# A change to a kernel

A Trainium2 kernel in raw Bass. Each change is traced through the code before it is run; then its result is given, and at the end why.

## The inputs

From the reference program:

~~~python
kernel_name = 'mk_pixart_resid_d1_seqx_r4_8a3e2f'
~~~

The reference program's inputs, by name, type and shape:

~~~text
x: float32 [8, 256, 512]
ctx_2048: float32 [8, 256, 512]
itok_B_779_1933: int32 [8]
L0_ffn_up_w: float32 [64, 128, 512]
L0_ffn_down_w: float32 [64, 512, 128]
L0_ffn_up_scale: float32 [64, 128]
L0_ffn_down_scale: float32 [64, 512]
L0_ffn_output_scale: float32 [64]
L0_ffn_norm_weight: float32 [512]
~~~

## The kernel

This version passes the check below. Parts that the changes do not touch are left out, as marked.

~~~python
import math
from contextlib import ExitStack
import concourse.bass as bass
from concourse import mybir
F32 = mybir.dt.float32
F16 = mybir.dt.float16
BF16 = mybir.dt.bfloat16
I32 = mybir.dt.int32
U32 = mybir.dt.uint32
ALU = mybir.AluOpType
ACT = mybir.ActivationFunctionType
AX = mybir.AxisListType
ABSMAX = bass.bass_isa.ReduceOp.absmax
P = 128
B, C, L = 8, 256, 512
HD = 32
HEADS = B * C // HD
GROUPS = B * C // P
GH = P // HD
KC = L // P
EXPERTS, HID = 64, 128
CLUSTERS = 8
BLK = 32
BLOCKS = 128
TOKENS = GROUPS * P
TILES = BLOCKS * BLK // P
TB = P // BLK
CH = 1024
NUP = EXPERTS * HID * KC // CH
# ... lines 30 to 38 left out
YROW = L + 4
C_ID, C_TRI, C_ROWP, C_SELP = 0, 128, 256, 384
C_E64, C_CL64, C_ONES, C_A32, C_SELA, C_TOK, C_P, C_CL8, C_END = 512, 576, 640, 768, 800, 832, 848, 849, 857
def constants():
# ... lines 43 to 48 left out
    c[:, C_SELP:C_SELP + P] = p % TB == r // BLK
    c[:, C_E64:C_E64 + EXPERTS] = np.arange(EXPERTS)
    c[:, C_CL64:C_CL64 + EXPERTS] = np.arange(EXPERTS) // CLUSTERS
    c[:, C_ONES:C_ONES + P] = 1
    c[:, C_A32:C_A32 + TILES] = np.arange(TILES)
    c[:, C_SELA:C_SELA + TILES] = p // TB == np.arange(TILES)[None, :]
    c[:, C_TOK:C_TOK + GROUPS] = p + P * np.arange(GROUPS)[None, :] + 1
    c[:, C_P:C_P + 1] = p
    c[:, C_CL8:C_CL8 + CLUSTERS] = np.arange(CLUSTERS)
    return c
def build(nc, x, ctx_k, ctx_v, klen, up_h, dn_h, us_h, ds_h, os_h, w_h, cst_h, out,
          split_d, ytab, sctab):
    stack = ExitStack()
    with stack:
        def sb(name, shape, dt):
            return stack.enter_context(nc.sbuf_tensor(name, shape, dt))
        def sem(name):
            return stack.enter_context(nc.semaphore(name))
        w_up = sb("w_up", [P, KC, EXPERTS, HID], BF16)
        w_dn = sb("w_dn", [P, EXPERTS, L], BF16)
        ident16 = sb("ident16", [P, P], F16)
        sums_h = sb("sums_h", [P, KC * EXPERTS], F32)
# ... lines 71 to 73 left out
        wn = sb("wn", [P, KC], F32)
        arena = sb("arena", [P, ARENA], F32)
        used = [0, 0]
        def carve(phase, words):
            a = used[phase]
            used[phase] += words
            assert used[phase] <= ARENA, used
            return arena[:, a:a + words]
        stage = carve(0, 2 * CH).rearrange("p (s n) -> p s n", s=2)
        pt = carve(0, 2 * KC * L).rearrange("p (s c q) -> p s c q", s=2, c=KC)
        qst = carve(0, 2 * GH * L // 2).bitcast(F16).rearrange("p (g j q) -> p g j q", g=2, j=GH)
        kst = carve(0, 2 * GH * L // 2).bitcast(F16).rearrange("p (g j q) -> p g j q", g=2, j=GH)
        vt = carve(0, 2 * KC * 2 * 7 * HD).rearrange("p (g c k n) -> p g c k n", g=2, c=KC, k=2)
# ... lines 87 to 94 left out
        mx = sb("mx", [P, 2, KC], F32)
        mhl = sb("mhl", [P, 2, KC, 2], F16)
# ... lines 97 to 101 left out
        sm2 = sb("sm2", [P, 16], F32)
        kpow = sb("kpow", [P, 4], F32)
        halves = sb("halves", [P, 2], F32)
        lnk = sb("lnk", [P, B], F32)
        klen_i = sb("klen_i", [P, B], I32)
        cst = carve(1, C_END)
        ident = cst[:, C_ID:C_ID + P]
        rows = carve(1, 4 * YROW).rearrange("p (s n) -> p s n", s=4)
        sigw = carve(1, KC * (EXPERTS + CLUSTERS)).rearrange("p (c e) -> p c e", c=KC)
        csum = carve(1, KC * CLUSTERS).rearrange("p (c e) -> p c e", c=KC)
        ds_sb = carve(1, L)
        os_sb = carve(1, 1)
        scale_sb = carve(1, L)
# ... lines 115 to 125 stand in the diff
        ends = carve(1, P)
        ended = carve(1, P // 2).bitcast(F16)
        slot_i = carve(1, 3 * GROUPS).bitcast(I32).rearrange("p (k g) -> p k g", k=3)
        slot_p = carve(1, GROUPS * P // 2).bitcast(F16).rearrange("p (g n) -> p g n", g=GROUPS)
        slot_a = carve(1, GROUPS * TILES // 2).bitcast(F16).rearrange("p (g n) -> p g n", g=GROUPS)
        tri16 = carve(1, P // 2).bitcast(F16)
        ones16 = carve(1, P // 2).bitcast(F16)
        absent = carve(1, TILES)
        token_of = carve(1, TILES).bitcast(I32)
        expert_of = carve(1, BLOCKS).bitcast(I32)
# ... lines 136 to 141 stand in the diff
        scl = carve(1, 2 * L).rearrange("p (s n) -> p s n", s=2)
        base = carve(1, 2 * L).rearrange("p (s n) -> p s n", s=2)
        res = carve(1, 4 * L).rearrange("p (s n) -> p s n", s=4)
        work = [res.rearrange("p s n -> p (s n)")[:, k * GROUPS * EXPERTS:(k + 1) * GROUPS * EXPERTS]
                .rearrange("p (g e) -> p g e", g=GROUPS) for k in range(2)]
        live = carve(1, P)
        us_of = carve(1, BLOCKS)
        sq_ps = stack.enter_context(nc.psum_tensor("sq_ps", [P, 2, L], F32))
        pv_ps = stack.enter_context(nc.psum_tensor("pv_ps", [P, L], F32))
        mt_ps = stack.enter_context(nc.psum_tensor("mt_ps", [P, L], F32))
        st_ps = stack.enter_context(nc.psum_tensor("st_ps", [P, 4, L], F32))
        banks = [sq_ps[:, 0, :], sq_ps[:, 1, :], pv_ps[:, :], mt_ps[:, :]]
        const_in = sem("const_in")
# ... lines 155 to 187 left out
        moments2_ready = sem("moments2_ready")
        ln2_step = sem("ln2_step")
        y_done = sem("y_done")
        y_out = sem("y_out")
        w_in = [sem("w_in0"), sem("w_in1")]
        sign_done = sem("sign_done")
        sums_done = sem("sums_done")
        scale_in = sem("scale_in")
        mags_ready = sem("mags_ready")
        mags_all = sem("mags_all")
        ffn_step = sem("ffn_step")
        sig_tiles = sem("sig_tiles")
        csum_ready = sem("csum_ready")
# ... lines 201 to 207 stand in the diff
        score_copied = sem("score_copied")
        onehot_ready = sem("onehot_ready")
        rank_done = sem("rank_done")
        count_done = sem("count_done")
        nblk_ready = sem("nblk_ready")
        start_done = sem("start_done")
        ended_ready = sem("ended_ready")
        expert_done = sem("expert_done")
        expert_ready = sem("expert_ready")
        slots_ready = sem("slots_ready")
        list_done = sem("list_done")
        list_ready = sem("list_ready")
        clean = sem("clean")
# ... lines 221 to 223 left out
        slot_t = sem("slot_t")
        xhi_ready = sem("xhi_ready")
        xlo_ready = sem("xlo_ready")
        up_done = sem("up_done")
        live_ready = sem("live_ready")
        us_done = sem("us_done")
        hid_ready = sem("hid_ready")
        hhi_ready = sem("hhi_ready")
        hlo_ready = sem("hlo_ready")
        down_done = sem("down_done")
        scl_in = [sem("scl_in0"), sem("scl_in1")]
        base_ready = sem("base_ready")
        prod_ready = sem("prod_ready")
# ... lines 237 to 242 stand in the diff
        class Head:
            def __init__(self, i, jj):
                self.n, self.j, self.slot = 8 * i + jj, jj % GH, jj % 2
                self.g, self.par = 2 * i + jj // GH, jj // GH % 2
                self.pair = 4 * i + jj // 2
                self.exists = not isinstance(i, int) or 0 <= self.n < HEADS
        def settle(eng):
            eng.sem_inc(settled[eng.engine], 1)
        def ok(g):
            return not isinstance(g, int) or 0 <= g < GROUPS
        def bodies(eng, body, last=1):
            body(0)
# ... lines 255 to 263 left out
        def _(sp):
            sp.dma_start(ident_in, cst_h[:, C_ID:C_ID + P]).then_inc(const_in, 16)
            sp.dma_start(klen_i[:, :], bass.AP(klen.tensor, 0, [[0, P], [1, B]])).then_inc(const_in, 16)
            sp.dma_start(us[0:EXPERTS, :], us_h).then_inc(const_in, 16)
            sp.dma_start(wn[:, :], w_h).then_inc(const_in, 16)
            def load_in(g):
# ... lines 270 to 272 left out
                sp.dma_start(xin, x[bass.ds(g, 1)].rearrange("a p q -> (a p) q")).then_inc(xk_in, 16)
                sp.dma_start(kin, ctx_k[bass.ds(g, 1)].rearrange("a p q -> (a p) q")).then_inc(xk_in, 16)
            def put_parts(g):
# ... lines 276 to 278 left out
                sp.dma_start(split_d[bass.ds(g, 1)].rearrange("a p s q -> (a p) s q"), parts)\
                    .then_inc(split_out, 16)
            def load_stacks(g, par):
# ... lines 282 to 284 left out
                if not isinstance(g, int):
# ... lines 286 to 289 left out
                src = split_d[bass.ds(g, 1)].rearrange("a (j d) s q -> d (a j) s q", j=GH)
                for r, (sq, sk) in enumerate(((0, 2), (0, 3), (1, 2))):
                    rows = slice(r * HD, (r + 1) * HD)
                    sp.dma_start(qst[rows, par], src[:, :, sq]).then_inc(stack_in, 16)
                    sp.dma_start(kst[rows, par], src[:, :, sk]).then_inc(stack_in, 16)
            def load_v(g, par):
# ... lines 296 to 298 left out
                for e in range(2):
                    sp.dma_start(
                        vt[:, par, :, :, e * 4 * HD:(e * 4 + 1) * HD].rearrange("p c k n -> p (c k) n"),
                        ctx_v[bass.ds(g, 1), e].rearrange("a p c n -> (a p) c n")).then_inc(v_in, 16)
            def load_res(g, par):
                wait(sp, x2_done, g - 1)
                sp.dma_start(xres[:, par], x[bass.ds(g, 1)].rearrange("a p q -> (a p) q"))\
                    .then_inc(xres_in, 16)
            def put_y(g):
# ... lines 308 to 310 left out
                sp.dma_start(ytab[bass.ds(g, 1)].rearrange("a p q -> (a p) q"), ytile)\
# ... lines 312 to 334 left out
        def _(pe):
            def scores_q(h, half):
# ... lines 337 to 341 left out
                for t in range(2):
                    q = (2 * half + t) * P
                    mm = pe.matmul(sq_ps[:, t, :], qst[0:96, h.par, h.j, q:q + P],
                                   kst[0:96, h.par, h.j, :], start=True, stop=True)
                mm.then_inc(sq_done, 1)
            def max_rows(h):
# ... lines 348 to 351 left out
                for t in range(KC):
                    mm = pe.matmul(mt_ps[96:98, t * P:(t + 1) * P], mhl[:, h.slot, t, :], ident16[:, :],
                                   start=True, stop=True)
                mm.then_inc(mrow_done, 1)
            def scores_k(h, half):
                wait(pe, mrow_copied, h.n + 1)
                wait(pe, exp_done, 2 * h.n - 1 + half)
                for c in (2 * half, 2 * half + 1):
                    mm = pe.matmul(st_ps[:, c, :], kst[0:98, h.par, h.j, c * P:(c + 1) * P],
                                   qst[0:98, h.par, h.j, :], start=True, stop=True)
                mm.then_inc(st_done, 1)
            def values(h, half):
# ... lines 364 to 367 left out
                if half == 0 and h.slot == 0:
                    wait(pe, att_evac, h.pair)
                wait(pe, exp_done, 2 * h.n + 1 + half)
                e = h.slot
                for c in (2 * half, 2 * half + 1):
                    mm = pe.matmul(pv_ps[:, :], vt[:, h.par, c, h.j // 2, 3 * HD * e:3 * HD * e + P],
                                   pt[:, h.slot, c, :], start=(e == 0 and c == 0),
                                   stop=(e == 1 and c == KC - 1))
                if half == 1:
                    mm.then_inc(pv_done, 1)
# ... lines 378 to 395 left out
        def _(act):
            def load_w(h):
# ... lines 398 to 400 left out
                act.dma_start(stage[:, h.slot], (up_h, dn_h)[h.slot][bass.ds(h.pair, 1)]
                              .rearrange("a p n -> (a p) n")).then_inc(w_in[h.slot], 16)
# ... lines 403 to 418 left out
            def exps(h, half):
# ... lines 420 to 422 left out
                act.activation(pt[:, h.slot, 2 * half:2 * half + 2, :], st_ps[:, 2 * half:2 * half + 2, :],
                               ACT.Exp, scale=expscale[:, bass.ds(h.g, 1)]).then_inc(exp_done, 1)
            def evacuate(h):
                if not h.exists:
                    return
                rows = slice(64 * (h.j // 2), 64 * (h.j // 2) + 64)
# ... lines 429 to 431 left out
                act.activation(rden[rows, h.par], pv_ps[64:128, :], ACT.Copy)
                act.activation(att[rows, h.par], pv_ps[0:64, :], ACT.Copy).then_inc(att_evac, 1)
            def signs(h):
                wait(act, w_in[h.slot], 16 * h.pair + 16)
                dst = (w_up[:, :, :, :].rearrange("p c e h -> p (c e h)"),
                       w_dn[:, :, :].rearrange("p e n -> p (e n)"))[h.slot]
                act.activation(dst[:, bass.ds(h.pair * CH, CH)], stage[:, h.slot], ACT.Sign)\
# ... lines 439 to 448 left out
            def body(i):
                for jj in range(2 * GH):
                    h = Head(i, jj)
                    if h.slot == 1:
# ... lines 453 to 466 left out
        def _(dve):
# ... lines 468 to 473 left out
            dve.tensor_scalar(lnk[:, :], lnk[:, :], ATT_SCALE / (Q_SCALE * K_SCALE), None, ALU.mult)\
                .then_inc(setup_dve, 1)
            def prep_stats(g):
# ... lines 477 to 481 left out
                dve.tensor_reduce(small[:, 0:1], kin, AX.X, ALU.max, apply_absolute_value=True)\
# ... lines 483 to 487 left out
            def prep_kpow(g, b):
# ... lines 489 to 497 left out
                dve.tensor_scalar(kpow[:, 2:3].bitcast(I32), kpow[:, 1:2].bitcast(I32), -1.0,
                                  float(0x7F000000 + (12 << 23)), ALU.mult, ALU.add)\
                    .then_inc(kpow_step, 1)
                wait(dve, setup_dve, 2)
                dve.tensor_tensor(expscale[:, bass.ds(g, 1)], kpow[:, 1:2], lnk[:, bass.ds(b, 1)],
                                  ALU.mult).then_inc(kpow_step, 1)
            def prep_k(g):
# ... lines 505 to 508 left out
                dve.tensor_scalar(parts[:, 2], kin, kpow[:, 2:3], None, ALU.mult).then_inc(hi_ready, 1)
                wait(dve, hi_ready, 2 * g + 1)
                dve.scalar_tensor_tensor(parts[:, 3], kin, kpow[:, 2:3], parts[:, 2], ALU.mult,
# ... lines 512 to 519 left out
            def reduce_scores(h, half):
# ... lines 521 to 525 left out
                dve.tensor_reduce(mx[:, h.slot, 2 * half:2 * half + 2], sq_ps[:, :, :], AX.X,
                                  ALU.max, negate=True).then_inc(max_done, 1)
            def split_maxima(h):
# ... lines 529 to 532 left out
                dve.tensor_scalar(mhl[:, h.slot, :, 0], mx[:, h.slot, :], 1.0 / K_SCALE, None, ALU.mult)\
                    .then_inc(mhi_done, 1)
                wait(dve, mhi_done, h.n + 1)
                dve.scalar_tensor_tensor(mhl[:, h.slot, :, 1], mx[:, h.slot, :], 1.0 / K_SCALE,
                                         mhl[:, h.slot, :, 0], ALU.mult, ALU.subtract)\
                    .then_inc(mneg_done, 1)
            def invert(g, par, q):
# ... lines 540 to 544 left out
                cols = slice(q * P, (q + 1) * P)
                dve.reciprocal(rden[:, par, cols], rden[:, par, cols]).then_inc(rden_done, 1)
# ... lines 547 to 555 left out
            def sum_signs(h):
# ... lines 557 to 560 left out
                src = w_up[:, :, :, :].rearrange("p c e h -> p (c e h)")
                dve.tensor_reduce(sums_h[:, bass.ds(8 * k, 8)],
                                  src[:, bass.ds(k * CH, CH)].rearrange("p (e h) -> p e h", h=HID),
                                  AX.X, ALU.add).then_inc(sums_done, 1)
# ... lines 565 to 595 left out
            for q in range(KC):
# ... lines 597 to 599 left out
        def _(pool):
# ... lines 601 to 609 left out
            def ln1(g):
# ... lines 611 to 618 left out
                pool.tensor_scalar(sml[:, 0:1], mv[:, 1:2], LN_EPS, None, ALU.add).then_inc(ln1_step, 1)
# ... lines 620 to 623 left out
                pool.tensor_scalar(sml[:, 2:3], sml[:, 1:2], Q_SCALE, None, ALU.mult).then_inc(ln1_step, 1)
                wait(pool, ln1_step, s + 3)
                pool.tensor_tensor(sml[:, 4:5], mv[:, 0:1], sml[:, 2:3], ALU.mult).then_inc(ln1_step, 1)
                wait(pool, ln1_step, s + 4)
                settle(pool)
                pool.tensor_scalar(sml[:, 3:4], sml[:, 4:5], -1.0, None, ALU.mult).then_inc(ln1_step, 1)
            def residual(g, par):
                if not ok(g):
                    return
                wait(pool, rden_done, KC * g + KC)
                pool.tensor_tensor(att[:, par], att[:, par], rden[:, par], ALU.mult).then_inc(ratio_done, 1)
                wait(pool, ratio_done, g + 1)
                wait(pool, xres_in, 16 * g + 16)
                pool.tensor_tensor(att[:, par], att[:, par], xres[:, par], ALU.add).then_inc(x2_done, 1)
            def ln2(g):
# ... lines 639 to 641 left out
                def step(ins):
                    steps[0] += 1
                    ins.then_inc(ln2_step, 1)
                    wait(pool, ln2_step, LN2_STEPS * g + steps[0])
                    settle(pool)
# ... lines 647 to 650 left out
                step(pool.tensor_scalar(c[0], mv2[:, 1:2], LN_EPS, None, ALU.add))
                step(pool.tensor_tensor(c[1], c[0], halves[:, 0:1], ALU.pow))
                step(pool.tensor_tensor(c[2], c[0], halves[:, 1:2], ALU.pow))
                step(pool.tensor_tensor(c[3], c[1], c[1], ALU.mult))
                step(pool.tensor_tensor(c[3], c[3], mv2[:, 1:2], ALU.mult))
                step(pool.tensor_scalar(c[3], c[3], RMS_EPS, None, ALU.add))
                step(pool.tensor_tensor(c[4], c[3], halves[:, 0:1], ALU.pow))
                step(pool.tensor_tensor(c[5], c[3], halves[:, 1:2], ALU.pow))
                step(pool.tensor_tensor(c[6], c[1], c[4], ALU.mult))
                step(pool.tensor_tensor(c[8], c[6], mv2[:, 0:1], ALU.mult))
                step(pool.tensor_scalar(c[7], c[8], -1.0, None, ALU.mult))
                wait(pool, y_out, 16 * g)
                settle(pool)
                step(pool.tensor_scalar(ytile[:, L:L + 1], c[2], 1.0, c[5], ALU.add, ALU.mult))
# ... lines 665 to 678 left out
        def passes(eng, body, n, first=1, last=1):
            for i in range(first):
                body(i)
            with eng.Fori(first, n - last) as i:
                body(i)
            for i in range(n - last, n):
                body(i)
        class Tile:
            def __init__(self, i, jj, count=TILES, per_pass=4):
                self.n, self.par, self.slot = per_pass * i + jj, jj % 2, jj % per_pass
                self.turn = per_pass // 2 * i + jj // 2
                self.slot_turn = i + jj // per_pass
                self.exists = not isinstance(i, int) or 0 <= self.n < count
        def registers(eng, name):
            return [[eng.alloc_register(f"{name}{par}{b}") for b in range(TB)] for par in range(2)]
        def load_experts(eng, regs, tile):
            settle(eng)
            eng.load(regs[tile.par], expert_of[0:1, bass.ds(TB * tile.n, TB)])
        def expert(eng, regs, tile, b):
            return eng.snap(regs[tile.par][b], min_val=0, max_val=EXPERTS - 1)
        @block.sync
        def _(sp):
            sp.dma_start(cst, cst_h).then_inc(cst_in, 16)
            sp.dma_start(ds_sb[0:EXPERTS], ds_h).then_inc(scale_in, 16)
            sp.dma_start(os_sb[0:EXPERTS], os_h).then_inc(scale_in, 16)
            sp_regs = registers(sp, "sp_expert")
            def load_rows(tile):
# ... lines 706 to 714 stand in the diff
                load_experts(sp, sp_regs, tile)
                for b in range(TB):
                    e = expert(sp, sp_regs, tile, b)
# ... lines 718 to 729 stand in the diff
            sp.wait_ge(expert_ready, 1)
            passes(sp, body_scales, TILES // 4)
# ... lines 732 to 747 stand in the diff
                wait(pe, xt_ready, g + 1)
                wait(pe, score_copied, g - 1)
                for c in range(KC):
                    mm = pe.matmul(banks[par][:, 0:EXPERTS + CLUSTERS], xt[:, par, c], sigw[:, c],
# ... lines 752 to 766 stand in the diff
                               start=(g == 0), stop=(g == GROUPS - 1))
            mm.then_inc(count_done, 1)
            for half in range(2):
                cols = slice(half * L, (half + 1) * L)
                pe.matmul(st_ps[:, half, :], tri16, flat[:, cols], start=True, stop=True)
                mm = pe.matmul(st_ps[:, 2 + half, :], ones16, flat[:, cols], start=True, stop=True)
            mm.then_inc(rank_done, 1)
            pe.wait_ge(nblk_ready, 1)
            pe.matmul(banks[0][:, 0:EXPERTS], nblk[0:EXPERTS], tri16[0:EXPERTS, 0:EXPERTS],
                      start=True, stop=True)
            pe.matmul(banks[1][0:EXPERTS, 0:P], tri16[0:EXPERTS, 0:EXPERTS], nblk[0:EXPERTS],
                      start=True, stop=True).then_inc(start_done, 1)
            pe.wait_ge(ended_ready, 1)
            pe.matmul(banks[3][:, 0:BLOCKS], ones16[0:EXPERTS], ended[0:EXPERTS],
                      start=True, stop=True).then_inc(expert_done, 1)
            pe.wait_ge(live_ready, 1)
            pe.matmul(banks[1][:, 0:BLOCKS], us[0:EXPERTS], live[0:EXPERTS],
                      start=True, stop=True).then_inc(us_done, 1)
            pe.wait_ge(slots_ready, 1)
            for g in range(GROUPS):
                mm = pe.matmul(banks[2][:, 0:TILES], slot_p[:, g], slot_a[:, g],
                               start=(g == 0), stop=(g == GROUPS - 1))
            mm.then_inc(list_done, 1)
            def turn_slots(tile):
# ... lines 791 to 793 left out
                wait(pe, gathered[tile.slot], 16 * tile.slot_turn + 16)
                wait(pe, xlo_ready, t - 1)
                for c in range(KC):
                    mm = pe.transpose(t_ps[par][:, c, :], rows[:, tile.slot, c * P:(c + 1) * P], ident)
                mm.then_inc(slot_t, 1)
            def up(tile):
                t, par = tile.n, tile.par
                wait(pe, xlo_ready, t + 1)
                wait(pe, hid_ready, t - 1)
                load_experts(pe, pe_regs, tile)
                for b in range(TB):
                    e = expert(pe, pe_regs, tile, b)
# ... lines 806 to 814 stand in the diff
                    return
                t, par = tile.n, tile.par
                wait(pe, hlo_ready, t + 1)
                wait(pe, prod_ready, t - 1)
                for b in range(TB):
                    e = expert(pe, pe_regs, tile, b)
                    w = w_dn[:, bass.ds(e, 1), :].rearrange("p a n -> p (a n)")
                    for k in range(2):
                        mm = pe.matmul(banks[par], hz[:, par, k, b * P:(b + 1) * P], w,
                                       start=(b == 0 and k == 0), stop=(b == TB - 1 and k == 1))
                mm.then_inc(down_done, 1)
            def body_slots(i):
                for k in range(4):
                    turn_slots(Tile(i, k + 1))
                    up(Tile(i, k))
                    down(Tile(i, k - 1))
            pe.wait_ge(expert_ready, 1)
            turn_slots(Tile(0, 0))
            passes(pe, body_slots, TILES // 4)
            down(Tile(TILES // 4 - 1, 3))
        @block.scalar
        def _(act):
            sums = sums_h[:, :].rearrange("p (c e) -> p c e", c=KC)
            act.activation(sigw[:, :, 0:EXPERTS], sums, ACT.Sign).then_inc(sig_tiles, 1)
            act.wait_ge(csum_ready, 1)
            act.activation(sigw[:, :, EXPERTS:], csum[:, :, :], ACT.Sign).then_inc(sig_clusters, 1)
            def copy_xt(tile):
                if not tile.exists:
                    return
                g, par = tile.n, tile.par
                wait(act, tok_t, g + 1)
                wait(act, score_done, g - 1)
# ... lines 847 to 855 stand in the diff
                t, par = tile.n, tile.par
                wait(act, slot_t, t + 1)
                wait(act, up_done, t - 1)
                for c in range(KC):
                    ins = act.activation(xhl[:, par, 0, c], st_ps[:, par, c * P:(c + 1) * P], ACT.Copy,
                                         scale=wn[:, c:c + 1])
                ins.then_inc(xhi_ready, 1)
            def residual(tile):
                t, par = tile.n, tile.par
                wait(act, gathered[tile.slot], 16 * tile.slot_turn + 16)
                wait(act, res_ready, t - 1)
                act.activation(base[:, par], rows[:, tile.slot, 0:L], ACT.Identity,
                               bias=rows[:, tile.slot, L + 1:L + 2], scale=rows[:, tile.slot, L:L + 1])\
                    .then_inc(base_ready, 1)
            def body_slots(i):
                for k in range(4):
                    split_high(Tile(i, k + 1))
                    residual(Tile(i, k))
            split_high(Tile(0, 0))
            passes(act, body_slots, TILES // 4)
        @block.vector
        def _(dve):
            n = [0]
            def step(ins):
                n[0] += 1
                ins.then_inc(ffn_step, 1)
                dve.wait_ge(ffn_step, n[0])
            sigs = sigw[:, :, :]
            dve.tensor_reduce(mags[:, 0:1], wn[:, :], AX.X, ALU.max, apply_absolute_value=True)\
                .then_inc(mags_ready, 1)
            step(dve.memset(mags[:, 1:2], 0.0))
            dve.tensor_reduce(mags[0:EXPERTS, 1:2], us[0:EXPERTS], AX.X, ALU.max,
# ... lines 888 to 890 left out
            dve.tensor_reduce(csum[:, :, :], sigs[:, :, 0:EXPERTS].rearrange(
                "p c (a b) -> p c a b", b=EXPERTS // CLUSTERS), AX.X, ALU.add).then_inc(csum_ready, 1)
# ... lines 893 to 896 left out
            step(dve.tensor_scalar(powers[:, 4:6].bitcast(I32), powers[:, 2:4].bitcast(I32), -1.0,
                                   float(0x7F000000), ALU.mult, ALU.add))
            step(dve.tensor_scalar(wn[:, :], wn[:, :], powers[:, 4:5], X_SCALE, ALU.mult, ALU.mult))
            step(dve.tensor_scalar(us[0:EXPERTS], us[0:EXPERTS], powers[0:EXPERTS, 5:6], H_SCALE / X_SCALE,
                                   ALU.mult, ALU.mult))
            dve.wait_ge(sig_clusters, 1)
            dve.tensor_tensor(sigs, sigs, wn[:, :].unsqueeze(2).to_broadcast(
                [P, KC, EXPERTS + CLUSTERS]), ALU.mult).then_inc(sig_ready, 1)
            step(dve.tensor_scalar(powers[:, 0:1], powers[:, 2:3], powers[:, 3:4], 1.0 / H_SCALE,
                                   ALU.mult, ALU.mult))
            dve.wait_ge(scale_in, 32)
            dve.tensor_scalar(scale_sb[0:EXPERTS], ds_sb[0:EXPERTS], os_sb[0:EXPERTS, 0:1],
                              powers[0:EXPERTS, 0:1], ALU.mult, ALU.mult).then_inc(sctab_ready, 1)
            dve.wait_ge(cst_in, 16)
            dve.tensor_copy(tri16, cst[:, C_TRI:C_TRI + P])
            dve.memset(ones16, 1.0)
# ... lines 913 to 947 stand in the diff
            step(dve.tensor_scalar(counts_i[0:EXPERTS], counts_i[0:EXPERTS], int(math.log2(BLK)), None,
                                   ALU.arith_shift_right))
            dve.tensor_copy(nblk[0:EXPERTS], counts_i[0:EXPERTS]).then_inc(nblk_ready, 1)
            dve.wait_ge(start_done, 1)
            step(dve.tensor_scalar(before[:, 0, :], banks[0][:, 0:EXPERTS], float(BLK), None, ALU.mult))
            dve.wait_ge(nblk_ready, 1)
            step(dve.tensor_tensor(ends[0:EXPERTS], banks[1][0:EXPERTS, 0:P], nblk[0:EXPERTS], ALU.add))
            block_no = cst[0:EXPERTS, C_ROWP:C_ROWP + P]
            step(dve.tensor_tensor(ended[0:EXPERTS], ends[0:EXPERTS], block_no, ALU.is_le))
            dve.tensor_tensor(live[0:EXPERTS], banks[1][0:EXPERTS, 0:P], block_no, ALU.is_le)\
                .then_inc(ended_ready, 1)
            dve.wait_ge(ended_ready, 1)
            dve.tensor_tensor(live[0:EXPERTS], live[0:EXPERTS], ended[0:EXPERTS], ALU.subtract)\
                .then_inc(live_ready, 1)
            dve.wait_ge(rank_done, 1)
            for g in range(1, GROUPS):
                k = g - 1
                step(dve.tensor_tensor(before[:, g, :], before[:, k, :],
                                       st_ps[:, 2 + k // 8, (k % 8) * EXPERTS:(k % 8 + 1) * EXPERTS],
                                       ALU.add))
            dve.wait_ge(expert_done, 1)
            dve.tensor_scalar(expert_of, banks[3][:, 0:BLOCKS], float(EXPERTS - 1), None, ALU.min)\
                .then_inc(expert_ready, 1)
            dve.wait_ge(us_done, 1)
            step(dve.tensor_copy(us_of, banks[1][:, 0:BLOCKS]))
# ... lines 973 to 980 stand in the diff
            step(dve.tensor_copy(lo_f, slot_i[:, 1]))
            step(dve.tensor_copy(hi_f, slot_i[:, 2]))
            step(dve.tensor_tensor(slot_p, per_expert(C_ROWP, P), per_tile(lo_f, P), ALU.is_equal))
            step(dve.tensor_tensor(slot_a, per_expert(C_A32, TILES), per_tile(hi_f, TILES),
                                   ALU.is_equal))
            dve.tensor_tensor(slot_a, slot_a, per_tile(cst[:, C_TOK:C_TOK + GROUPS], TILES), ALU.mult)\
                .then_inc(slots_ready, 1)
            dve.wait_ge(list_done, 1)
            step(dve.tensor_scalar(absent, banks[2][:, 0:TILES], 0.5, 1e6, ALU.is_lt, ALU.mult))
            dve.scalar_tensor_tensor(token_of, banks[2][:, 0:TILES], -1.0, absent, ALU.add, ALU.add)\
                .then_inc(list_ready, 1)
            def split_low(tile):
                if not tile.exists:
                    return
                t, par = tile.n, tile.par
                wait(dve, xhi_ready, t + 1)
                for c in range(KC):
                    ins = dve.scalar_tensor_tensor(xhl[:, par, 1, c], st_ps[:, par, c * P:(c + 1) * P],
                                                   wn[:, c:c + 1], xhl[:, par, 0, c], ALU.mult,
                                                   ALU.subtract)
                ins.then_inc(xlo_ready, 1)
            def hidden(tile):
# ... lines 1003 to 1015 stand in the diff
                wait(dve, hhi_ready, t + 1)
                dve.scalar_tensor_tensor(low, src, 0.0, high, ALU.max, ALU.subtract)\
                    .then_inc(hlo_ready, 1)
            def scaled(tile):
                if not tile.exists:
                    return
                t, par = tile.n, tile.par
                wait(dve, down_done, t + 1)
                wait(dve, scl_in[par], 16 * TB * (tile.turn + 1))
                wait(dve, scattered[tile.slot], 16 * tile.slot_turn)
                dve.tensor_tensor(res[:, tile.slot], banks[par], scl[:, par], ALU.mult)\
                    .then_inc(prod_ready, 1)
                wait(dve, prod_ready, t + 1)
                wait(dve, base_ready, t + 1)
                dve.tensor_tensor(res[:, tile.slot], res[:, tile.slot], base[:, par], ALU.add)\
                    .then_inc(res_ready, 1)
            def body_slots(i):
                for k in range(4):
# ... lines 1034 to 1040 stand in the diff
            scaled(Tile(TILES // 4 - 1, 3))
        @block.gpsimd
# ... lines 1043 to 1052 stand in the diff
                    return
                t, k = tile.n, tile.slot
                wait(pool, slot_t, t - 3)
                wait(pool, base_ready, t - 3)
                settle(pool)
                pool.tensor_copy(gidx[:, k:k + 1], token_of[:, bass.ds(t, 1)]).then_inc(gidx_ready, 1)
                wait(pool, gidx_ready, t + 1)
                settle(pool)
                pool.indirect_dma_start(
                    rows[:, k], None, ytab.rearrange("g p n -> (g p) n"),
                    bass.IndirectOffsetOnAxis(ap=gidx[:, k:k + 1], axis=0),
                    bounds_check=TOKENS - 1, oob_is_err=False).then_inc(gathered[k], 16)
            def finish(tile):
                if not tile.exists:
                    return
                t, k = tile.n, tile.slot
                wait(pool, scattered[k], 16 * tile.slot_turn)
                settle(pool)
                pool.tensor_copy(sidx[:, k:k + 1], token_of[:, bass.ds(t, 1)]).then_inc(sidx_ready, 1)
# ... lines 1072 to 1074 left out
                pool.indirect_dma_start(
                    out, bass.IndirectOffsetOnAxis(ap=sidx[:, k:k + 1], axis=0),
                    res[:, k], None, bounds_check=TOKENS - 1, oob_is_err=False)\
                    .then_inc(scattered[k], 16)
            def body_slots(i):
                for k in range(4):
                    gather(Tile(i, k + 3))
                    finish(Tile(i, k - 1))
            pool.wait_ge(list_ready, 1)
            for k in range(3):
                gather(Tile(0, k))
            passes(pool, body_slots, TILES // 4, first=2, last=1)
            finish(Tile(TILES // 4 - 1, 3))
# ... lines 1088 to 1090 left out
def lay_out(i):
# ... lines 1092 to 1095 left out
    return {
        "x": a["x"].reshape(GROUPS, P, L),
        "ctx_k": ctx.reshape(GROUPS, P, L),
        "ctx_v": ctx.reshape(GROUPS, 2, 2, HD, KC, P).transpose(0, 2, 5, 4, 1, 3).reshape(
            GROUPS, 2, P, KC * 2, HD),
        "klen": a["itok_B_779_1933"],
        "up_h": up.reshape(8, 8, HID, KC, P).transpose(3, 0, 4, 1, 2).reshape(NUP, P, CH),
# ... lines 1103 to 1106 left out
        "w_h": a["L0_ffn_norm_weight"].reshape(KC, P).T,
        "cst_h": constants(),
    }
def kernel(**inputs):
# ... lines 1111 to 1122 left out
    split_d = nc.dram_tensor("split_d", (GROUPS, P, 4, L), F16, kind="Internal").ap()
    ytab = nc.dram_tensor("ytab", (GROUPS, P, YROW), F32, kind="Internal").ap()
    sctab = nc.dram_tensor("sctab", (EXPERTS, L), F32, kind="Internal").ap()
    build(nc, *args, out, split_d, ytab, sctab)
    res = run_bass_kernel_spmd(nc, [arrays], core_ids=[0])
    return res.results[0]["out_0"].reshape(B, C, L)
~~~

## The check

Each version is built for the chip and then run in the instruction-level simulator with its race detector on. The run must end, and the outputs must be finite and agree with the reference within bounds. A version can fail by a data race, a semaphore race, a deadlock, NaN or inf, wrong values, a read of memory that it has not written, or a refusal by the build. The simulator fills memory that was never written with NaN and refuses most reads of bytes that still belong to an earlier tile.

## Change 1, to the kernel above

~~~diff
--- before.py
+++ after.py
@@ -115,11 +115,13 @@
         mags = carve(1, 4)
         powers = carve(1, 6)
         xt = carve(1, 2 * L).rearrange("p (s c n) -> p s c n", s=2, c=KC)
-        score = carve(1, GROUPS * (EXPERTS + CLUSTERS)).rearrange("p (g e) -> p g e", g=GROUPS)
-        ckey = carve(1, GROUPS * CLUSTERS).rearrange("p (g e) -> p g e", g=GROUPS)
+        score = carve(1, 4 * (EXPERTS + CLUSTERS)).rearrange("p (g e) -> p g e", g=4)
+        near = carve(1, 8 * EXPERTS).rearrange("p (k g e) -> p k g e", k=2, g=4)
+        ckey = carve(1, 4 * CLUSTERS).rearrange("p (g e) -> p g e", g=4)
         before = carve(1, GROUPS * EXPERTS).rearrange("p (g e) -> p g e", g=GROUPS)
         onehot = carve(1, GROUPS * EXPERTS // 2).bitcast(F16).rearrange("p (g e) -> p g e", g=GROUPS)
-        pick = [carve(1, GROUPS) for _ in range(6)]
+        pick = [carve(1, 4) for _ in range(4)]
+        slot_f, lo_f, hi_f = [carve(1, GROUPS) for _ in range(3)]
         counts = carve(1, P)
         counts_i = carve(1, P).bitcast(I32)
         nblk = carve(1, P // 2).bitcast(F16)
@@ -136,6 +138,7 @@
         gidx = carve(1, 4).bitcast(I32)
         sidx = carve(1, 4).bitcast(I32)
         xhl = carve(1, 2 * L).bitcast(F16).rearrange("p (s h c n) -> p s h c n", s=2, h=2, c=KC)
+        hparts = carve(1, 4 * P).rearrange("p (s b n) -> p s b n", s=2, b=TB)
         hid = carve(1, 2 * P).rearrange("p (s n) -> p s n", s=2)
         DIAG = TB * (P + BLK)
         hz = carve(1, 2 * DIAG).bitcast(F16).rearrange("p (s h n) -> p s h n", s=2, h=2)
@@ -201,7 +204,7 @@
         sig_clusters = sem("sig_clusters")
         sig_ready = sem("sig_ready")
         sctab_ready = sem("sctab_ready")
-        row_in = [sem("row_in0"), sem("row_in1")]
+        row_in = [sem(f"row_in{k}") for k in range(4)]
         tok_t = sem("tok_t")
         xt_ready = sem("xt_ready")
         score_done = sem("score_done")
@@ -237,6 +240,8 @@
         res_ready = sem("res_ready")
         scattered = [sem(f"scattered{k}") for k in range(4)]
         cst_in = sem("cst_in")
+        routed = sem("routed")
+        hsum_ready = sem("hsum_ready")
         def wait(eng, s, v):
             if not (isinstance(v, int) and v <= 0):
                 eng.wait_ge(s, v)
@@ -706,9 +711,9 @@
                 if not tile.exists:
                     return
                 g, par = tile.n, tile.par
-                wait(sp, tok_t, g - 1)
-                sp.dma_start(rows[:, par], ytab[bass.ds(g, 1)].rearrange("a p q -> (a p) q"))\
-                    .then_inc(row_in[par], 16)
+                wait(sp, tok_t, g - 3)
+                sp.dma_start(rows[:, tile.slot], ytab[bass.ds(g, 1)].rearrange("a p q -> (a p) q"))\
+                    .then_inc(row_in[tile.slot], 16)
             def load_scales(tile):
                 t, par = tile.n, tile.par
                 wait(sp, prod_ready, t - 1)
@@ -718,12 +723,12 @@
                     sp.dma_start(scl[b * BLK:(b + 1) * BLK, par],
                                  sctab[bass.ds(e, 1), :].broadcast_to([BLK, L])).then_inc(scl_in[par], 16)
             def body_rows(i):
-                for par in range(2):
-                    load_rows(Tile(i, par, GROUPS, 2))
+                for k in range(4):
+                    load_rows(Tile(i, k, GROUPS))
             def body_scales(i):
                 for k in range(4):
                     load_scales(Tile(i, k))
-            passes(sp, body_rows, GROUPS // 2)
+            passes(sp, body_rows, GROUPS // 4)
             sp.wait_ge(sctab_ready, 1)
             sp.dma_start(sctab, scale_sb[0:EXPERTS]).then_inc(sctab_out, 16)
             sp.wait_ge(sctab_out, 16)
@@ -732,16 +737,16 @@
         @block.tensor
         def _(pe):
             t_ps = [st_ps[:, k, :].rearrange("p (c n) -> p c n", c=KC) for k in range(2)]
-            h_ps = [st_ps[:, k, 0:P] for k in (2, 3)]
+            h_ps = [st_ps[:, k, 0:2 * P].rearrange("p (b k n) -> p b k n", b=TB, k=2) for k in (2, 3)]
             pe_regs = registers(pe, "pe_expert")
             def turn_rows(tile):
                 if not tile.exists:
                     return
                 g, par = tile.n, tile.par
-                wait(pe, row_in[par], 16 * tile.turn + 16)
+                wait(pe, row_in[tile.slot], 16 * tile.slot_turn + 16)
                 wait(pe, xt_ready, g - 1)
                 for c in range(KC):
-                    mm = pe.transpose(t_ps[par][:, c, :], rows[:, par, c * P:(c + 1) * P], ident)
+                    mm = pe.transpose(t_ps[par][:, c, :], rows[:, tile.slot, c * P:(c + 1) * P], ident)
                 mm.then_inc(tok_t, 1)
             def scores(tile):
                 g, par = tile.n, tile.par
@@ -752,15 +757,15 @@
                                    start=(c == 0), stop=(c == KC - 1))
                 mm.then_inc(score_done, 1)
             def body_scores(i):
-                for par in range(2):
-                    turn_rows(Tile(i, par + 1, GROUPS, 2))
-                    if par == 0 and isinstance(i, int) and i == 0:
+                for k in range(4):
+                    turn_rows(Tile(i, k + 1, GROUPS))
+                    if k == 0 and isinstance(i, int) and i == 0:
                         pe.wait_ge(sig_ready, 1)
-                    scores(Tile(i, par, GROUPS, 2))
+                    scores(Tile(i, k, GROUPS))
             pe.wait_ge(cst_in, 16)
-            turn_rows(Tile(0, 0, GROUPS, 2))
-            passes(pe, body_scores, GROUPS // 2)
-            pe.wait_ge(onehot_ready, 1)
+            turn_rows(Tile(0, 0, GROUPS))
+            passes(pe, body_scores, GROUPS // 4)
+            pe.wait_ge(onehot_ready, GROUPS // 4)
             flat = onehot[:, :, :].rearrange("p g e -> p (g e)")
             for g in range(GROUPS):
                 mm = pe.matmul(banks[2][0:EXPERTS, 0:P], onehot[:, g, :], ones16,
@@ -806,9 +811,8 @@
                     cols = slice(b * BLK, (b + 1) * BLK)
                     for c in range(KC):
                         w = w_up[:, c, bass.ds(e, 1), :].rearrange("p a h -> p (a h)")
-                        for k in range(2):
-                            mm = pe.matmul(h_ps[par][:, cols], w, xhl[:, par, k, c, cols],
-                                           start=(c == 0 and k == 0), stop=(c == KC - 1 and k == 1))
+                        mm = pe.matmul(h_ps[par][:, b], w, xhl[:, par, :, c, cols],
+                                       start=(c == 0), stop=(c == KC - 1))
                 mm.then_inc(up_done, 1)
             def down(tile):
                 if not tile.exists:
@@ -847,9 +851,9 @@
                 act.activation(xt[:, par].rearrange("p c n -> p (c n)"), st_ps[:, par, :], ACT.Copy)\
                     .then_inc(xt_ready, 1)
             def body_rows(i):
-                for par in range(2):
-                    copy_xt(Tile(i, par, GROUPS, 2))
-            passes(act, body_rows, GROUPS // 2)
+                for k in range(4):
+                    copy_xt(Tile(i, k, GROUPS))
+            passes(act, body_rows, GROUPS // 4)
             def split_high(tile):
                 if not tile.exists:
                     return
@@ -913,35 +917,44 @@
             def copy_scores(tile):
                 g, par = tile.n, tile.par
                 wait(dve, score_done, g + 1)
-                dve.tensor_copy(score[:, bass.ds(g, 1), :].rearrange("p a e -> p (a e)"),
-                                banks[par][:, 0:EXPERTS + CLUSTERS]).then_inc(score_copied, 1)
+                dve.tensor_copy(score[:, tile.slot], banks[par][:, 0:EXPERTS + CLUSTERS])\
+                    .then_inc(score_copied, 1)
+            def per_tile(col, width, tiles=GROUPS):
+                return col.unsqueeze(2).to_broadcast([P, tiles, width])
+            def per_expert(c0, width, tiles=GROUPS):
+                return cst[:, c0:c0 + width].unsqueeze(1).to_broadcast([P, tiles, width])
+            top, first, ttop, expert_no = pick
+            def route(i):
+                done = [0]
+                def route_step(ins):
+                    done[0] += 1
+                    ins.then_inc(routed, 1)
+                    wait(dve, routed, 10 * i + done[0])
+                a, b = near[:, 0], near[:, 1]
+                tiles_s, clusters_s = score[:, :, 0:EXPERTS], score[:, :, EXPERTS:]
+                wait(dve, score_copied, 4 * i + 4)
+                route_step(dve.tensor_reduce(top, clusters_s, AX.X, ALU.max))
+                route_step(dve.tensor_tensor(ckey, clusters_s, per_tile(top, CLUSTERS, 4), ALU.is_lt))
+                route_step(dve.scalar_tensor_tensor(ckey, ckey, 64.0, per_expert(C_CL8, CLUSTERS, 4),
+                                                    ALU.mult, ALU.add))
+                route_step(dve.tensor_reduce(first, ckey, AX.X, ALU.min))
+                route_step(dve.tensor_tensor(a, per_expert(C_CL64, EXPERTS, 4),
+                                             per_tile(first, EXPERTS, 4), ALU.not_equal))
+                route_step(dve.scalar_tensor_tensor(b, a, -3e38, tiles_s, ALU.mult, ALU.add))
+                route_step(dve.tensor_reduce(ttop, b, AX.X, ALU.max))
+                route_step(dve.tensor_tensor(a, b, per_tile(ttop, EXPERTS, 4), ALU.is_lt))
+                route_step(dve.scalar_tensor_tensor(b, a, 128.0, per_expert(C_E64, EXPERTS, 4),
+                                                    ALU.mult, ALU.add))
+                route_step(dve.tensor_reduce(expert_no, b, AX.X, ALU.min))
+                dve.tensor_tensor(onehot[:, bass.ds(4 * i, 4), :], per_expert(C_E64, EXPERTS, 4),
+                                  per_tile(expert_no, EXPERTS, 4), ALU.is_equal)\
+                    .then_inc(onehot_ready, 1)
             def body_scores(i):
-                for par in range(2):
-                    copy_scores(Tile(i, par, GROUPS, 2))
-            passes(dve, body_scores, GROUPS // 2)
-            def per_tile(col, width):
-                return col.unsqueeze(2).to_broadcast([P, GROUPS, width])
-            def per_expert(c0, width):
-                return cst[:, c0:c0 + width].unsqueeze(1).to_broadcast([P, GROUPS, width])
-            top, first, ttop, expert_no, lo_f, hi_f = pick
-            tiles_s, clusters_s = score[:, :, 0:EXPERTS], score[:, :, EXPERTS:]
-            dve.wait_ge(score_copied, GROUPS)
-            step(dve.tensor_reduce(top, clusters_s, AX.X, ALU.max))
-            step(dve.tensor_tensor(ckey, clusters_s, per_tile(top, CLUSTERS), ALU.is_lt))
-            step(dve.scalar_tensor_tensor(ckey, ckey, 64.0, per_expert(C_CL8, CLUSTERS),
-                                          ALU.mult, ALU.add))
-            step(dve.tensor_reduce(first, ckey, AX.X, ALU.min))
+                for k in range(4):
+                    copy_scores(Tile(i, k, GROUPS))
+                route(i)
+            passes(dve, body_scores, GROUPS // 4)
             a, b = work
-            step(dve.tensor_tensor(a, per_expert(C_CL64, EXPERTS), per_tile(first, EXPERTS),
-                                   ALU.not_equal))
-            step(dve.scalar_tensor_tensor(b, a, -3e38, tiles_s, ALU.mult, ALU.add))
-            step(dve.tensor_reduce(ttop, b, AX.X, ALU.max))
-            step(dve.tensor_tensor(a, b, per_tile(ttop, EXPERTS), ALU.is_lt))
-            step(dve.scalar_tensor_tensor(b, a, 128.0, per_expert(C_E64, EXPERTS),
-                                          ALU.mult, ALU.add))
-            step(dve.tensor_reduce(expert_no, b, AX.X, ALU.min))
-            dve.tensor_tensor(onehot, per_expert(C_E64, EXPERTS), per_tile(expert_no, EXPERTS),
-                              ALU.is_equal).then_inc(onehot_ready, 1)
             dve.wait_ge(count_done, 1)
             step(dve.tensor_scalar(counts_i[0:EXPERTS], banks[2][0:EXPERTS, 0:P], float(BLK - 1), None,
                                    ALU.add))
@@ -973,8 +986,8 @@
             ranks = st_ps[:, 0:2, :].rearrange("p c (g e) -> p (c g) e", e=EXPERTS)
             step(dve.tensor_tensor(a, before, ranks, ALU.add))
             step(dve.tensor_tensor(b, a, onehot, ALU.mult))
-            step(dve.tensor_reduce(top, b, AX.X, ALU.add))
-            step(dve.tensor_copy(slot_i[:, 0], top))
+            step(dve.tensor_reduce(slot_f, b, AX.X, ALU.add))
+            step(dve.tensor_copy(slot_i[:, 0], slot_f))
             step(dve.tensor_scalar(slot_i[:, 1], slot_i[:, 0], P - 1, None, ALU.bitwise_and))
             step(dve.tensor_scalar(slot_i[:, 2], slot_i[:, 0], int(math.log2(P)), None,
                                    ALU.arith_shift_right))
@@ -1003,13 +1016,17 @@
                 t, par = tile.n, tile.par
                 wait(dve, up_done, t + 1)
                 wait(dve, hlo_ready, t - 1)
+                dve.tensor_tensor(
+                    hparts[:, par], st_ps[:, 2 + par, 0:2 * P].rearrange("p (b n) -> p b n", b=TB),
+                    us_of[:, bass.ds(TB * t, TB)].unsqueeze(2).to_broadcast([P, TB, 2 * BLK]),
+                    ALU.mult).then_inc(hid_ready, 1)
+                wait(dve, hid_ready, t + 1)
                 src = hid[:, par].rearrange("p (b n) -> p b n", n=BLK)
-                dve.tensor_tensor(src, st_ps[:, 2 + par, 0:P].rearrange("p (b n) -> p b n", n=BLK),
-                                  us_of[:, bass.ds(TB * t, TB)].unsqueeze(2).to_broadcast([P, TB, BLK]),
-                                  ALU.mult).then_inc(hid_ready, 1)
+                dve.tensor_tensor(src, hparts[:, par, :, 0:BLK], hparts[:, par, :, BLK:], ALU.add)\
+                    .then_inc(hsum_ready, 1)
                 high, low = [hz[:, par, k].rearrange("p (b n) -> p b n", n=P + BLK)[:, :, 0:BLK]
                              for k in range(2)]
-                wait(dve, hid_ready, t + 1)
+                wait(dve, hsum_ready, t + 1)
                 wait(dve, down_done, t - 1)
                 settle(dve)
                 dve.tensor_scalar(high, src, 0.0, None, ALU.max).then_inc(hhi_ready, 1)
@@ -1034,7 +1051,7 @@
                     split_low(Tile(i, k + 1))
                     hidden(Tile(i, k))
                     scaled(Tile(i, k - 1))
-            dve.wait_ge(clean, 3)
+            dve.wait_ge(clean, 2)
             dve.wait_ge(expert_ready, 1)
             split_low(Tile(0, 0))
             passes(dve, body_slots, TILES // 4, first=2)
@@ -1043,10 +1060,8 @@
         def _(pool):
             pool.wait_ge(mags_ready, 2)
             pool.partition_all_reduce(mags[:, 2:4], mags[:, 0:2], P, ABSMAX).then_inc(mags_all, 1)
-            pool.memset(rows[:, 2:4], 0.0).then_inc(clean, 1)
             pool.memset(hz[:, 0], 0.0).then_inc(clean, 1)
             pool.memset(hz[:, 1], 0.0).then_inc(clean, 1)
-            pool.wait_ge(clean, 3)
             pool.wait_ge(tok_t, GROUPS)
             def gather(tile):
                 if not tile.exists:
~~~

### Trace

1. The hunks, in order.
 - Carves: `score` and `ckey` shrink to 4 groups. `near`, `slot_f, lo_f, hi_f` and `hparts` are new, and `pick` becomes 4 × 4 words.
 - Semaphores: `row_in` grows to 4; `routed` and `hsum_ready` are new.
 - SP: `load_rows` uses four `rows` slots, with wait `g - 3` and passes of 4.
 - PE: `h_ps` is 256 columns, `turn_rows` goes by slot, the scores run in passes of 4, `onehot_ready` is awaited at 4, and `up` uses one matmul per `c`.
 - ACT: `copy_xt` runs in passes of 4.
 - DVE: `route(i)` runs per pass, `slot_f` replaces `top`, and `hidden` gets a multiply and an add. `clean` is awaited at 2.
 - Pool: the `rows[:, 2:4]` memset and the `clean` wait go.

2. Space and shapes. Removed: 1152 + 128 + 96 = 1376 words. Added: 288 + 512 + 32 + 16 + 48 = 896, plus `hparts` 512, so phase 1 grows by 32 words, or 128 bytes. `ARENA` is on a left-out line, so the total cannot be formed. The printed phase 1 carves reach about 17.3K words. The printed phase 0 carves reach 13.8K with the attention buffers still to add, so phase 1 need not set the size. `near` is 2·4·64 = 512 and `hparts` 2·4·64 = 512; both fit their views.

3. The row ring. `GROUPS` is 16, so `passes(..., 4)` runs body(0), a loop over i = 1, 2, then body(3). `Tile(i, k, GROUPS)` has n = 4i+k, slot k and slot_turn i.
 - g = 0..3 load with no wait. g = 4 waits `tok_t` 1, which is the transpose of g = 0, the previous user of slot 0. g = 15 waits 12, which covers g = 11 in slot 3.
 - PE: `turn_rows(Tile(i, 4))` has slot 0, slot_turn i+1 and n = 4i+4, so it waits `row_in[0]` at 16(i+1)+16. For n = 4 that is 32, the second load of slot 0. At i = 3, n = 16 does not exist and returns; in the loop n reaches 12 at most.
 - Can two loads on one semaphore mix? The second is issued only after `tok_t`, which follows the full wait on the first. The Trainium skill on DMA asks for one semaphore per in-flight slot, and this gives exactly that.

4. Parity of `t_ps`, `xt` and `banks`: jj % 2 equals n % 2, since 4i is even. `turn_rows` waits `xt_ready` g−1, covering copy g−2 of that bank. `scores` waits `score_copied` g−1, covering the copy of g−2. PE and DVE therefore work on different banks or in order.

5. Does `copy_scores` overwrite `score` while `route` still reads it? The last reader is step 6, `scalar_tensor_tensor(b, a, -3e38, tiles_s, ...)`, followed by `wait(dve, routed, 10 * i + done[0])`. The copies of the next pass are issued after it.
 The steps count: top, ckey, ckey, first, a, b, ttop, a, b, expert_no, which is ten and matches `10 * i`. Pass 0 waits 1..10, pass 1 waits 11..20, pass 3 ends at 40. Only these instructions increment `routed`.
 `wait(dve, score_copied, 4 * i + 4)` covers the four copies.

6. The `onehot` write is not awaited by DVE within the pass, and it reads `expert_no`. The next pass rewrites `expert_no` at step 10, after waiting for its own step 9. The Trainium skill says VectorE's queue is strict FIFO, and nine awaited DVE instructions plus four copies stand between, so the read is over.
 The writes go to disjoint groups 0–3, 4–7, 8–11 and 12–15, all 16 groups. PE waits `onehot_ready` 4 = `GROUPS // 4`, so the count matmul sees the whole of it.
 The constants read in `route` come after `dve.wait_ge(cst_in, 16)`.

7. Bank reuse after routing. `banks[0]` is rewritten by the `nblk` matmul after the counts, which follow `onehot_ready` 4, itself later than the score copies on DVE. `st_ps` banks 0 and 1 are rewritten by the rank matmuls after `scores` of g = 15 waited `xt_ready` 16. `work` is now first written by `tensor_tensor(a, before, ranks, ...)`, then `b`, both in full. `slot_f` is written before its copy.

8. `up`. `xhl[:, par, :, c, cols]` is [128, 2, 32], 64 moving columns, and the output `h_ps[par][:, b]` is [128, 2, 32], contiguous inside one bank: 4·64 = 256 fp32, 1 KiB.
 Does `start` for b = 1 harm b = 0? It clears the written bits of the whole bank, but the Trainium skill on PSUM says data stays, and b = 0 has already finished its four matmuls. No group is reopened afterwards. High and low parts land in columns 0:32 and 32:64 of each block.

9. `hidden`. The product reads 256 columns as [P, 4, 64] and `us_of` broadcast to the same shape. Then `wait(dve, hid_ready, t + 1)`, the add of halves into `hid` [P, 4, 32], and `wait(dve, hsum_ready, t + 1)` before `high`. That gives us·hi + us·lo, the former sum apart from rounding.
 Rewriting `hparts[par]` or `hid[par]` at t is covered by `wait(dve, hlo_ready, t - 1)`, since `low` of t−2 follows the add of t−2. PE rewrites the bank only after `hid_ready` t−1, and `hid_ready` still comes from the only PSUM reader. Both SBUF inputs of the add start at partition 0.

10. The removed memset. It gave `rows[:, 2:4]` finite contents where the gather skips out-of-bounds tokens. Who writes slots 2 and 3 now? `load_rows` for g = 2, 3 and onward, whole rows of `YROW`, last g = 14 and 15. Skipped gather rows thus keep older finite token rows, as slots 0 and 1 did. Their results belong to absent tokens, whose scatter is out of bounds and dropped.
 Is the gather ordered after those loads and their readers? `pool.wait_ge(tok_t, GROUPS)` stays, and every transpose first waited for its load's full 16.

11. The `clean` count: two memsets remain and DVE waits 2. PE reads `hz` only after `hlo_ready`, which DVE raises after that wait. Dropping Pool's own wait removes only the order of memset before gather into `rows`, and no memset of `rows` is left. Pool never reads `hz`.

12. The barrier between the two blocks is on left-out lines; slots 2 and 3 overlay phase 0 buffers as slots 0 and 1 do.

13. No fault follows from the printed lines. The riskiest new access is the gather into `rows` slots 2 and 3 without the memset, closed by the four-slot `load_rows` and `pool.wait_ge(tok_t, GROUPS)`. Next is the reuse of the small routing buffers, closed by the ten `routed` waits. The remaining doubt is the unseen `ARENA`. The forecast is that the version passes.

Verdict before the run: it passes the check (chance of passing: 86 in 100).

### Result

The version passed the check.

## Why change 1 passed

A near version failed with a data race:

~~~text
RaceCondition: Single-core race (core 0)
WRITE(arena) without proper synchronization with prior op WRITE(arena) which is Pool instruction #383, but this WRITE is only synchronized with Pool instructions through #380. The current op is SDMA packets on HWDGE queue of SP (qSPDynamicHW) engines 0,1,2,3,4,5,6,7,8,9,10,11,12,13,14,15 (#217 on engine 0).
Prior Instruction I-6618 :  PL Memset out=[dt.float32@arena_set+1889:[[19800, 128], [1, 1032]]] mode=Const constant=0  update:S[clean]++1
[cut]
~~~

From that version to this one:

~~~diff
--- before.py
+++ after.py
@@ -1052,5 +1052,5 @@
                     hidden(Tile(i, k))
                     scaled(Tile(i, k - 1))
-            dve.wait_ge(clean, 3)
+            dve.wait_ge(clean, 2)
             dve.wait_ge(expert_ready, 1)
             split_low(Tile(0, 0))
@@ -1061,8 +1061,6 @@
             pool.wait_ge(mags_ready, 2)
             pool.partition_all_reduce(mags[:, 2:4], mags[:, 0:2], P, ABSMAX).then_inc(mags_all, 1)
-            pool.memset(rows[:, 2:4], 0.0).then_inc(clean, 1)
             pool.memset(hz[:, 0], 0.0).then_inc(clean, 1)
             pool.memset(hz[:, 1], 0.0).then_inc(clean, 1)
-            pool.wait_ge(clean, 3)
             pool.wait_ge(tok_t, GROUPS)
             def gather(tile):
~~~

The tightest place is the `rows` ring. `load_rows` now writes `rows[:, tile.slot]`, slots 0 to 3, and for g = 2 and 3 its only wait, `wait(sp, tok_t, g - 3)`, is skipped by `wait` because the value is not positive. Nothing printed in `load_rows` makes SP wait on Pool. The version is safe because Pool no longer writes those slots there: `pool.memset(rows[:, 2:4], 0.0)` is gone, and Pool's next write to them, the gather, stands behind `pool.wait_ge(tok_t, GROUPS)`.

The near version kept that memset. Its message names the Pool Memset of 1032 words at arena+1889. That is `rows[:, 2:4]`: 857 + 2·516 = 1889 and 2·516 = 1032. The later write is an SP DMA, synchronized with Pool only through #380 while the memset is #383. The DMA is not named further; likely it is a `load_rows` into slot 2 or 3. Two unordered writes to the same bytes are the race, a rule taken from the message. In the kernel before the change the memset was harmless because `load_rows` used `rows[:, par]`, slots 0 and 1 only.

With one memset fewer, `dve.wait_ge(clean, 2)` matches the two increments left. No chip run is shown.

The trace in hindsight. Steps 10 and 11 decided it: they name `load_rows` as the new writer of slots 2 and 3, keep `pool.wait_ge(tok_t, GROUPS)`, and note that "no memset of `rows` is left". They weighed the memset as a source of finite contents, and never asked whether it would collide with the unwaited loads of g = 2 and 3, which is what the near version hit. Step 2 recounts: 1376 words removed, 1408 added, phase 1 at 17324. Step 12 rested on left-out lines, and step 2 left `ARENA` open; the message's partition stride of 19800 words points to that size, so phase 1 fits, and the pass settles that it builds.

To carry over. When a buffer ring is widened onto slots that another engine cleared, check that the clear is removed or ordered before the first unwaited fill, and that the count awaited on its semaphore falls with it.
